# A change to a kernel

A Trainium2 kernel in raw Bass. Each change is traced through the code before it is run; then its result is given, and at the end why.

## The inputs

From the reference program:

~~~python
kernel_name = 'mk_perceiver_d1_seqx_r2_05b1f0'
~~~

The reference program's inputs, by name, type and shape:

~~~text
x: float32 [32, 32, 512]
ctx_1024: float32 [32, 257, 512]
mask_1x1xSxS2_ik0: int32 [1, 1, 32, 257]
L0_xattn_W_q: float32 [512, 512]
L0_xattn_b_q: float32 [512]
L0_xattn_W_k: float32 [512, 512]
L0_xattn_b_k: float32 [512]
L0_xattn_W_v: float32 [512, 512]
L0_xattn_b_v: float32 [512]
L0_xattn_W_o: float32 [512, 512]
L0_xattn_b_o: float32 [512]
L0_attn_Wq: float32 [512, 512]
L0_attn_Wk: float32 [512, 512]
L0_attn_Wv: float32 [512, 512]
L0_attn_Wg: float32 [512, 512]
L0_attn_bg: float32 [512]
L0_attn_Wo: float32 [512, 512]
L0_attn_bo: float32 [512]
L0_attn_ln_gamma: float32 [512]
L0_attn_ln_beta: float32 [512]
L0_ffn_W1: float32 [2048, 512]
L0_ffn_b1: float32 [2048]
L0_ffn_W2: float32 [512, 2048]
L0_ffn_b2: float32 [512]
~~~

## The kernel

This version passes the check below. Parts that the changes do not touch are left out, as marked.

~~~python
from contextlib import ExitStack
import numpy as np
import concourse.bass as bass
from concourse import mybir
ALU = mybir.AluOpType
ACT = mybir.ActivationFunctionType
AX_X = mybir.AxisListType.X
F32 = mybir.dt.float32
F32R = mybir.dt.float32r
BF16 = mybir.dt.bfloat16
I32 = mybir.dt.int32
RADD = bass.bass_isa.ReduceOp.add
P = 128
B, S, D = 32, 32, 512
KEYS = 257
KPAD = KEYS + 1
H, DH = 16, 32
C = D // P
HG = P // DH
T = B * S // P
SPT = P // S
FF = 2048
FC = FF // P
SCALE = float(DH) ** -0.5
MASKED = -(2.0 ** 100)
# ... lines 26 to 30 left out
def build_block(nc, x, ctx_t, last_t, mask, head_mask, ident, decay,
                w_xq, w_xk, w_xv, w_xo, w_q, w_k, w_v, w_g, w_o, w_1, w_2,
                b_xq, b_xk, b_xv, b_xo, b_g, b_o, gamma, beta, b_1, b_2, last_values, out):
    with ExitStack() as stack:
# ... lines 35 to 39 left out
        def sem(name):
            return stack.enter_context(nc.semaphore(name))
        K = 1024
        X = sb("X", [T, D], F32, 0)
        w1q = sb("w1q", [C, FF], BF16, 16 * K)
        w2q = sb("w2q", [FC, D], BF16, 32 * K)
        idf = sb("idf", [P], F32, 48 * K)
        idb = sb("idb", [P], BF16, 48 * K + 512)
# ... lines 48 to 55 left out
        x_norm, t_norm = norm_vectors("x", T), norm_vectors("t", 1)
        r_norm, y_norm = norm_vectors("r", 1), norm_vectors("y", 1)
        eps_ln, eps_retention = vec("eps_ln", [T]), vec("eps_retention", [1])
        minus_half, minus_one = vec("minus_half", [T]), vec("minus_one", [2])
        nmax, rowsum, rrow = vec("nmax", [C]), vec("rowsum", [C]), vec("rrow", [C])
        bxq, bxk, bxv = vec("bxq", [C]), vec("bxk", [C]), vec("bxv", [C])
        carrier = vec("carrier", [8])
        hmask = vec("hmask", [HG])
# ... lines 64 to 67 left out
        lastT = vec("lastT", [C, B])
        U = 51 * K
        assert small_at <= U
        R = U + 80 * K
        END = 229344 - BASE
        wk, wv = pair("wk", [C, D], U), pair("wv", [C, D], U + 16 * K)
        qT = pair("qT", [C, B * S], U + 32 * K)
        OT = sb("OT", [C, B * S], F32, U + 64 * K)
        row_xo = sb("row_xo", [D], F32, U + 64 * K)
        xT, wxq = pair("xT", [C, B * S], R), pair("wxq", [C, D], R + 32 * K)
        stage = [sb(f"stage{i}", [C, D], F32, R + 48 * K + 8 * K * i) for i in range(2)]
        xn = sb("xn", [2, D], F32, R + 64 * K)
        vlast = sb("vlast", [D], F32, R + 68 * K)
        ctxs = [pair("ctx0", [C, KPAD], R), pair("ctx1", [C, KPAD], R + 8256)]
        kT = pair("kT", [C, KPAD], R + 16512)
        at = R + 24768
        vals = sb("vals", [2, 2, D], F32, at)
        qbd = [pair("qbd0", [C, HG, S], at + 8 * K), pair("qbd1", [C, HG, S], at + 12 * K)]
        pT = sb("pT", [2, C, P], F32, at + 16 * K)
        last_part, o_sb = sb("last_part", [C, DH], F32, at + 20 * K), sb("o_sb", [C, DH], F32, at + 20 * K + 512)
        mbias = sb("mbias", [KEYS], F32, at + 22 * K)
        assert at + 22 * K + 4 * KEYS <= R + 48 * K
        at = R + 64 * K
        probs = sb("probs", [C, KEYS], F32, at)
        mask_i = sb("mask_i", [KEYS], I32, at + 6208 + 4128)
        mbias_early = sb("mbias_early", [KEYS], F32, at + 6208 + 4128 + 1056)
        raw = sb("raw", [C, KPAD], F32, at + 6208)
        v_last = [sb(f"v_last{i}", [C, DH], F32, at + 4160 + 512 * i) for i in range(2)]
        assert at + 6208 + 4128 + 1056 + 4 * KEYS <= END
        wxo = pair("wxo", [C, D], U + 48 * K)
        oT = pair("oT", [C, B * S], R)
        wt = {n: pair("w" + n, [C, D], U + 16 * K * m) for m, n in enumerate("qkvgo")}
        dec = sb("dec", [HG, C, P], F32, R + 32 * K)
        row_b1 = sb("row_b1", [FF], F32, R + 40 * K)
        row_gamma, row_beta, row_bg, row_bo, row_b2 = (
            sb(f"row_{n}", [D], F32, R + 64 * K + 2 * K * m) for m, n in enumerate(("gamma", "beta", "bg", "bo", "b2")))
        tn, rT_sb = sb("tn", [D], F32, R), sb("rT_sb", [C, P], F32, R)
        tT = pair("tT", [C, P], R + 2 * K)
        q_sb, k_sb = sb("q_sb", [D], F32, R + 6 * K), sb("k_sb", [D], F32, R + 8 * K)
        tqT, tkT = sb("tqT", [C, P], F32, R + 10 * K), sb("tkT", [C, P], F32, R + 12 * K)
        gT = pair("gT", [C, P], R + 10 * K)
        v_sb, z_sb, th_sb = (sb(n, [D], F32, R + (14 + 2 * m) * K) for m, n in enumerate(("v_sb", "z_sb", "th_sb")))
        s_sb = sb("s_sb", [HG, C, P], F32, R + 20 * K)
        r_sb, y_sb = sb("r_sb", [D], F32, R + 28 * K), sb("y_sb", [D], F32, R + 30 * K)
        h_sb, hq = sb("h_sb", [FF], F32, R + 48 * K), sb("hq", [FF], BF16, R + 56 * K)
        hqT = sb("hqT", [FC, P], BF16, R + 60 * K)
        yq, yqT = sb("yq", [D], BF16, R + 74 * K), sb("yqT", [C, P], BF16, R + 75 * K)
# ... lines 115 to 121 stand in the diff
        x_stats, x_moments, x_veps, x_rstd = sem("x_stats"), sem("x_moments"), sem("x_veps"), sem("x_rstd")
        x_scaled, x_turned, xT_high, xT_low = sem("x_scaled"), sem("x_turned"), sem("xT_high"), sem("xT_low")
        last_projected, last_kept, last_stored = sem("last_projected"), sem("last_kept"), sem("last_stored")
        q_projected, q_high, q_low = sem("q_projected"), sem("q_high"), sem("q_low")
        context_landed, context_high, context_split = sem("context_landed"), sem("context_high"), sem("context_split")
        last_landed, heads_spread = [sem("last0_landed"), sem("last1_landed")], sem("heads_spread")
        keys_projected, keys_high, keys_low = sem("keys_projected"), sem("keys_high"), sem("keys_low")
        values_projected, values_kept = sem("values_projected"), sem("values_kept")
        scores_ready, scores_masked, exps_ready = sem("scores_ready"), sem("scores_masked"), sem("exps_ready")
        sums_inverted, probs_ready = sem("sums_inverted"), sem("probs_ready")
        probs_turned, probs_kept = sem("probs_turned"), sem("probs_kept")
        last_weighed, mixed, mixed_kept = sem("last_weighed"), sem("mixed"), sem("mixed_kept")
        mixed_turned, OT_kept = sem("mixed_turned"), sem("OT_kept")
        ffn_landed = [sem("ffn0_landed"), sem("ffn1_landed")]
        ffn_summed, ffn_step, ffn_scaled = sem("ffn_summed"), sem("ffn_step"), sem("ffn_scaled")
        o_high, o_low, o_projected, o_added = sem("o_high"), sem("o_low"), sem("o_projected"), sem("o_added")
        rows_landed = sem("rows_landed")
        t_stats, t_moments, t_veps, t_rstd = sem("t_stats"), sem("t_moments"), sem("t_veps"), sem("t_rstd")
        t_scaled, t_turned, tT_high, tT_low = sem("t_scaled"), sem("t_turned"), sem("tT_high"), sem("tT_low")
        t_projected, qkv_kept = sem("t_projected"), sem("qkv_kept")
        gates_biased, tanh_ready, gates_ready = sem("gates_biased"), sem("tanh_ready"), sem("gates_ready")
        qk_turned, tqT_kept, tkT_kept = sem("qk_turned"), sem("tqT_kept"), sem("tkT_kept")
        s_ready, s_decayed, retained = sem("s_ready"), sem("s_decayed"), sem("retained")
        rT_kept, r_turned = sem("rT_kept"), sem("r_turned")
        r_stats, r_moments, r_veps, r_rstd = sem("r_stats"), sem("r_moments"), sem("r_veps"), sem("r_rstd")
        r_scaled, r_shifted, r_gated = sem("r_scaled"), sem("r_shifted"), sem("r_gated")
        g_turned, gT_high, gT_low = sem("g_turned"), sem("gT_high"), sem("gT_low")
        r_projected, r_added, t_rebiased = sem("r_projected"), sem("r_added"), sem("t_rebiased")
        y_stats, y_moments, y_veps, y_rstd = sem("y_stats"), sem("y_moments"), sem("y_veps"), sem("y_rstd")
        y_scaled, y_step, y_rounded, y_ready = sem("y_scaled"), sem("y_step"), sem("y_rounded"), sem("y_ready")
        y_turned, yT_kept = sem("y_turned"), sem("yT_kept")
        hidden, h_biased, h_active = sem("hidden"), sem("h_biased"), sem("h_active")
        h_step, h_rounded, h_ready = sem("h_step"), sem("h_rounded"), sem("h_ready")
        h_turned, hT_kept = sem("h_turned"), sem("hT_kept")
        ffn_projected, ffn_biased, out_ready, stored = (
            sem("ffn_projected"), sem("ffn_biased"), sem("out_ready"), sem("stored"))
        block = stack.enter_context(nc.Block())
        def later(n):
            return not isinstance(n, int) or n >= 1
        def hold(dve, place, signal, value):
            dve.wait_ge(signal, value)
            dve.memset(carrier[:, place:place + 1], 0.0)
        def chunked(w):
            return w.rearrange("(c p) n -> p c n", p=P)
        def product(pe, to, left, right):
            for c in range(C):
                for i, j in ((0, 0), (0, 1), (1, 0)):
                    last = pe.matmul(to, left(i, c), right(j, c), start=(c == 0 and i + j == 0),
                                     stop=(c == C - 1 and i == 1))
# ... lines 171 to 177 stand in the diff
        tail_rows = [(dec[:, :, :, :], decay), (row_b1[:, :], b_1.unsqueeze(0).broadcast_to([P, FF]))]
        tail_rows += [(r[:, :], v.unsqueeze(0).broadcast_to([P, D])) for r, v in (
            (row_gamma, gamma), (row_beta, beta), (row_bg, b_g), (row_bo, b_o), (row_b2, b_2))]
        def staged_ready(eng, n):
            eng.wait_ge(stage_landed[n % 2], 16 * (n // 2 + 1))
        QKVG_BANK = (0, 1, 3, 2)
        S_BANK = (5, 6, 3, 1)
        UP_BANK = (5, 6, 3, 4)
        @block.sync
        def _(sp):
            def load_weight(n):
                if n >= 2:
                    sp.wait_ge(weights_low, n - 1)
# ... lines 191 to 198 stand in the diff
            sp.dma_start(raw[:, :, 0:KEYS], ctx_t[:, :, 0, :].rearrange("c p k -> p c k")).then_inc(context_landed, 16)
            sp.wait_ge(last_kept, 1)
            sp.dma_start(last_values, vlast[0:B, :].rearrange("b (j w) -> b j w", j=HG)).then_inc(last_stored, 16)
            sp.wait_ge(last_stored, 16)
            def load_last(b, par):
                sp.dma_start(v_last[par][:, :, :],
                             last_values[bass.ds(b, 1), :, :].rearrange("b j w -> (b j) w").unsqueeze(1).broadcast_to(
                                 [HG, S, C * DH])).then_inc(last_landed[par], 16)
            load_last(0, 0)
            def load(b, par):
                sp.wait_ge(context_split, b)
                sp.dma_start(raw[:, :, 0:KEYS],
                             ctx_t[:, :, bass.ds(b, 1), :].rearrange("c p b k -> p c (b k)")).then_inc(context_landed, 16)
                if later(b - 1):
                    sp.wait_ge(last_weighed, b - 1)
                load_last(b, par)
            load(1, 1)
            with sp.Fori(1, B // 2) as i:
                load(2 * i, 0)
                load(2 * i + 1, 1)
            sp.wait_ge(ffn_step, 24)
            for n in range(3, 5):
                load_weight(n)
            sp.wait_ge(OT_kept, B)
            for dst, src in tail_rows:
                sp.dma_start(dst, src).then_inc(rows_landed, 16)
            for n in range(5, len(staged_weights)):
                load_weight(n)
            with sp.Fori(0, T) as t:
                sp.wait_ge(out_ready, t + 1)
                sp.dma_start(out[bass.ds(t * P, P), :], X[:, bass.ds(t, 1), :].rearrange("p t d -> p (t d)")).then_inc(stored, 16)
# ... lines 230 to 255 stand in the diff
                for m in range(C):
                    if m == 0 and later(b):
                        pe.wait_ge(keys_low, 4 * b)
                    if m in (1, 2) and later(b):
                        pe.wait_ge(values_kept, 2 * b - 2 + m)
                    if m == 3:
                        pe.wait_ge(keys_low, 4 * b + 1)
                    product(pe, bank[m % 3][:, 0:KPAD], lambda i, c: wk[i][:, c, m * P:(m + 1) * P],
                            lambda j, c: ctxs[par][j][:, c, :]).then_inc(keys_projected, 1)
            def project_values(b, par, half):
                pe.wait_ge(keys_low, 4 * b + 2 + half)
                product(pe, bank[1 + half][:, :], lambda i, c: ctxs[par][i][:, c, half * P:(half + 1) * P],
                        lambda j, c: wv[j][:, c, :]).then_inc(values_projected, 1)
            def score(b, par):
# ... lines 270 to 273 left out
                for g in range(C):
                    for i, j in ((0, 0), (0, 1), (1, 0)):
                        last = pe.matmul(bank[4 + g][:, 0:KPAD], qbd[par][i][:, g, :, :].rearrange("p j q -> p (j q)"),
                                         kT[j][:, g, :], start=(i + j == 0), stop=(i == 1))
                    last.then_inc(scores_ready, 1)
            def turn(b):
                pe.wait_ge(probs_ready, 4 * b + 4)
                for half in range(2):
                    for g in range(C):
                        last = pe.transpose(bank[4 + half][:, g * P:(g + 1) * P],
                                            probs[:, g, half * P:(half + 1) * P], idf[:, :])
                    last.then_inc(probs_turned, 1)
            def mix(b, par):
# ... lines 287 to 290 left out
                for g in range(C):
                    for half in range(2):
                        for j in range(HG):
                            h = HG * g + j
                            last = pe.matmul(bank[3][DH * j:DH * (j + 1), g * DH:(g + 1) * DH],
                                             pT[:, half, g, j * S:(j + 1) * S], vals[:, par, half, h * DH:(h + 1) * DH],
                                             start=(half == 0), stop=(half == 1))
                last.then_inc(mixed, 1)
            def turn_mixed(b):
                pe.wait_ge(mixed_kept, b + 1)
                pe.transpose(bank[3][:, P:2 * P], o_sb[:, :, :].rearrange("p g w -> p (g w)"), idf[:, :]).then_inc(mixed_turned, 1)
# ... lines 302 to 314 left out
            with pe.Fori(1, B // 2) as i:
                sequence(2 * i, 0)
                sequence(2 * i + 1, 1)
            turn_mixed(B - 2)
            turn(B - 1)
            mix(B - 1, 1)
            turn_mixed(B - 1)
            pe.wait_ge(weights_low, 4)
            pe.wait_ge(o_low, C)
            for t in range(T):
                if t >= 2:
                    pe.wait_ge(o_added, t - 1)
                product(pe, bank[t % 2][:, :], lambda i, c: oT[i][:, c, t * P:(t + 1) * P],
                        lambda j, c: wxo[j][:, c, :]).then_inc(o_projected, 1)
            pe.wait_ge(o_added, T)
            pe.wait_ge(weights_low, len(staged_weights))
            def turn_tokens(t):
# ... lines 332 to 334 left out
                for c in range(C):
                    last = pe.transpose(bank[2][:, c * P:(c + 1) * P], tn[:, c * P:(c + 1) * P], idf[:, :])
                last.then_inc(t_turned, 1)
            def project_tokens(t, n, ffn=True):
# ... lines 339 to 348 left out
                product(pe, bank[QKVG_BANK[n]][:, :], lambda i, c: tT[i][:, c, :],
                        lambda j, c: wt["qkvg"[n]][j][:, c, :]).then_inc(t_projected, 1)
            def turn_queries_keys(t):
                for n, source in enumerate((q_sb, k_sb)):
                    pe.wait_ge(qkv_kept, 3 * t + 1 + n)
                    for c in range(C):
                        last = pe.transpose(bank[n][:, c * P:(c + 1) * P], source[:, c * P:(c + 1) * P], idf[:, :])
                    last.then_inc(qk_turned, 1)
            def retention_scores(t):
                pe.wait_ge(tqT_kept, t + 1)
                pe.wait_ge(tkT_kept, t + 1)
                for j in range(HG):
                    if j == 2:
                        pe.wait_ge(qkv_kept, 3 * t + 3)
                    rows = slice(DH * j, DH * (j + 1))
# ... lines 364 to 367 left out
            def retain(t, ffn=True):
                if ffn:
                    pe.wait_ge(ffn_biased, t - 1)
                for j in range(HG):
                    pe.wait_ge(s_decayed, 4 * t + j + 1)
                    for g in range(C):
                        h = HG * g + j
# ... lines 375 to 377 left out
            def turn_retained(t):
                pe.wait_ge(rT_kept, t + 1)
                for c in range(C):
                    last = pe.transpose(bank[7][:, c * P:(c + 1) * P], rT_sb[:, c, :], idf[:, :])
                last.then_inc(r_turned, 1)
            def turn_gated(t):
                pe.wait_ge(r_gated, t + 1)
                for c in range(C):
                    last = pe.transpose(bank[2][:, c * P:(c + 1) * P], r_sb[:, c * P:(c + 1) * P], idf[:, :])
                last.then_inc(g_turned, 1)
            def project_gated(t, ffn=True):
# ... lines 389 to 391 left out
                product(pe, bank[4][:, :], lambda i, c: gT[i][:, c, :],
                        lambda j, c: wt["o"][j][:, c, :]).then_inc(r_projected, 1)
            def turn_quantised(t):
                pe.wait_ge(y_ready, t + 1)
                for c in range(C):
                    last = pe.transpose(bank_b[0][:, c * P:(c + 1) * P], yq[:, c * P:(c + 1) * P], idb[:, :])
# ... lines 398 to 405 left out
            def turn_hidden(t):
                for half in range(2):
                    pe.wait_ge(h_ready, 2 * t + 1 + half)
                    for c in range(FC // 2):
                        f = half * FC // 2 + c
                        last = pe.transpose(bank_b[5 + half][:, c * P:(c + 1) * P], hq[:, f * P:(f + 1) * P], idb[:, :])
# ... lines 412 to 445 left out
                    feed_up(t - 1, (0, 1))
                if front:
                    turn_retained(t)
                if back:
                    feed_up(t - 1, (2, 3))
            turn_tokens(0)
            tail(0, back=False, down=False)
            tail(1, down=False)
            with pe.Fori(2, T - 1) as t:
                tail(t)
            tail(T - 1, more=False)
            tail(T, front=False, more=False)
# ... lines 458 to 484 stand in the diff
                               bias=bxk[:, m:m + 1]).then_inc(keys_high, 1)
            def exponentiate(b, g):
                act.wait_ge(scores_masked, 4 * b + g + 1)
                act.activation(probs[:, g, :], probs[:, g, :], ACT.Exp, bias=nmax[:, g:g + 1], scale=-1.0,
                               accum_out=rowsum[:, g:g + 1]).then_inc(exps_ready, 1)
            def keep_values(b, par, half):
                act.wait_ge(values_projected, 2 * b + half + 1)
                act.activation(vals[:, par, half, :], bank[1 + half][:, :], ACT.Copy).then_inc(values_kept, 1)
            def keep_turned(b):
                for half in range(2):
                    act.wait_ge(probs_turned, 2 * b + half + 1)
                    act.activation(pT[:, half, :, :], bank[4 + half][:, :].rearrange("p (g n) -> p g n", g=C), ACT.Copy).then_inc(probs_kept, 1)
            def keep_output(b):
                act.wait_ge(mixed_turned, b + 1)
                act.activation(OT[:, :, bass.ds(b * S, S)], bank[3][:, P:2 * P].rearrange("p (j q) -> p j q", j=HG),
                               ACT.Copy).then_inc(OT_kept, 1)
# ... lines 501 to 528 left out
            with act.Fori(C + 1, B // 2) as i:
                sequence(2 * i, 0)
                sequence(2 * i + 1, 1)
            keep_output(B - 2)
            for g in range(C):
                exponentiate(B - 1, g)
            act.wait_ge(q_low, 2 * C)
            act.wait_ge(heads_spread, 2 * B)
            split_weight(3)
            keep_turned(B - 1)
            keep_output(B - 1)
            act.wait_ge(OT_kept, B)
            for g in range(C):
                act.activation(oT[0][:, g, :], OT[:, g, :], ACT.Identity, bias=bxv[:, g:g + 1]).then_inc(o_high, 1)
            for n in range(4, len(staged_weights)):
# ... lines 544 to 547 left out
                split_weight(n)
            def tokens_high(t):
                act.wait_ge(t_turned, t + 1)
                act.activation(tT[0][:, :, :], bank[2][:, :].rearrange("p (c n) -> p c n", c=C), ACT.Copy).then_inc(tT_high, 1)
            def keep_projected(t, n):
                act.wait_ge(t_projected, 4 * t + n + 1)
                act.activation((q_sb, k_sb, v_sb)[n][:, :], bank[QKVG_BANK[n]][:, :], ACT.Copy).then_inc(qkv_kept, 1)
            def keep_queries_keys(t):
                for n, (to, kept) in enumerate(((tqT, tqT_kept), (tkT, tkT_kept))):
                    act.wait_ge(qk_turned, 2 * t + n + 1)
                    act.activation(to[:, :, :], bank[n][:, :].rearrange("p (c n) -> p c n", c=C), ACT.Copy).then_inc(kept, 1)
            def activate_hidden(t):
                for n in range(4):
                    act.wait_ge(h_biased, 4 * t + n + 1)
                    part = h_sb[:, n * 512:(n + 1) * 512]
                    act.activation(part, part, ACT.Gelu).then_inc(h_active, 1)
            def tail(t, front=True, back=True, down=True, more=True):
# ... lines 565 to 569 left out
                if back:
                    act.wait_ge(g_turned, t)
                    act.activation(gT[0][:, :, :], bank[2][:, :].rearrange("p (c n) -> p c n", c=C), ACT.Copy,
# ... lines 573 to 575 left out
                if down:
                    for half in range(2):
                        act.wait_ge(h_turned, 2 * (t - 2) + half + 1)
                        act.activation(hqT[:, half * FC // 2:(half + 1) * FC // 2, :],
                                       bank_b[5 + half][:, :].rearrange("p (c n) -> p c n", n=P), ACT.Copy).then_inc(hT_kept, 1)
# ... lines 581 to 586 left out
                if back:
                    act.wait_ge(y_turned, t)
                    act.activation(yqT[:, :, :], bank_b[0][:, 0:D].rearrange("p (c n) -> p c n", c=C), ACT.Copy).then_inc(yT_kept, 1)
                if front:
                    act.wait_ge(retained, t + 1)
                    act.activation(rT_sb[:, :, :], bank[7][:, :].rearrange("p (g n) -> p g n", g=C), ACT.Copy).then_inc(rT_kept, 1)
# ... lines 593 to 597 left out
            tail(T - 1, more=False)
            tail(T, front=False, more=False)
            tail(T + 1, front=False, back=False, more=False)
        @block.gpsimd
        def _(pool):
            pool.memset(minus_half[:, :], -0.5).then_inc(exponents_set, 1)
            pool.memset(minus_one[:, :], -1.0).then_inc(exponents_set, 1)
            pool.memset(eps_ln[:, :], ATT_EPS).then_inc(exponents_set, 1)
            pool.memset(eps_retention[:, :], RET_EPS).then_inc(exponents_set, 1)
            pool.wait_ge(exponents_set, 4)
            def invert_deviation(norm, eps, n, n_moments, moments, veps, rstd, t):
                _, mom, ve, rs = norm
                pool.wait_ge(moments, n_moments)
# ... lines 611 to 617 stand in the diff
                               ALU.add).then_inc(residual_biased, 1)
            pool.wait_ge(q_low, 2 * C)
            def spread_heads(b, par):
                if later(b - 1):
                    pool.wait_ge(scores_ready, 4 * (b - 1))
                for i in range(2):
                    source = qT[i][:, :, bass.ds(b * S, S)].bitcast(F32).unsqueeze(2).broadcast_to([P, C, HG, S])
                    pool.tensor_tensor(qbd[par][i][:, :, :, :], source,
                                       hmask[:, :].unsqueeze(1).unsqueeze(3).broadcast_to([P, C, HG, S]),
                                       ALU.mult).then_inc(heads_spread, 1)
            w1_chunks = [w_1[c * P:(c + 1) * P, :] for c in range(C)]
            w2_chunks = [w_2[c * 512:(c + 1) * 512, :].rearrange("(f p) d -> p f d", p=P) for c in range(C)]
            chunks = (w1_chunks + w2_chunks) * 2
# ... lines 631 to 639 left out
            def scale_weights():
                steps = (
# ... lines 642 to 644 left out
                    lambda: pool.tensor_scalar(w_scale[:, :], w_total[:, :], 1.0 / (FF * D), QUANT_EPS, ALU.mult, ALU.max),
# ... lines 646 to 649 left out
            def quantise_chunk(n, between):
                m = n - 8
                chunk_ready(n)
                at = flat[n % 2]
                to = w1q[:, m, :] if m < C else w2q[:, 4 * (m - C):4 * (m - C + 1), :].rearrange("p f d -> p (f d)")
                pool.tensor_scalar(at, at, w_inv[:, m // C:m // C + 1], ROUND, ALU.mult, ALU.add).then_inc(ffn_step, 1)
                pool.wait_ge(ffn_step, 3 * m + 1)
                pool.tensor_scalar(at, at, ROUND, 1.0, ALU.subtract, ALU.min).then_inc(ffn_step, 1)
                pool.wait_ge(ffn_step, 3 * m + 2)
                between()
                pool.tensor_scalar(to, at, -1.0, None, ALU.max).then_inc(ffn_step, 1)
                pool.wait_ge(ffn_step, 3 * m + 3)
                if n + 2 < 16:
                    load_chunk(n + 2)
            spread_heads(0, 0)
            spread_heads(1, 1)
            pool.wait_ge(weights_low, 3)
            load_chunk(0)
            load_chunk(1)
            for n in range(8):
                spread_heads(2 + n, n % 2)
                pass_chunk(n)
            scale_weights()
            for n in range(8, 16):
                spread_heads(2 * n - 6, 0)
                quantise_chunk(n, lambda: spread_heads(2 * n - 5, 1))
            with pool.Fori(13, B // 2) as i:
                spread_heads(2 * i, 0)
                spread_heads(2 * i + 1, 1)
            def add_bias(t):
                pool.wait_ge(t_scaled, t + 1)
                at = X[:, bass.ds(t, 1), :].rearrange("p t d -> p (t d)")
                pool.tensor_tensor(at, at, row_bo[:, :], ALU.add).then_inc(t_rebiased, 1)
            def deviations(t):
                invert_deviation(t_norm, eps_ln, 1, t + 2, t_moments, t_veps, t_rstd, t + 1)
                add_bias(t + 1)
                invert_deviation(y_norm, eps_ln, 1, t, y_moments, y_veps, y_rstd, t - 1)
                invert_deviation(r_norm, eps_retention, 1, t + 1, r_moments, r_veps, r_rstd, t)
            invert_deviation(t_norm, eps_ln, 1, 1, t_moments, t_veps, t_rstd, 0)
            pool.wait_ge(rows_landed, 16 * len(tail_rows))
            add_bias(0)
            invert_deviation(t_norm, eps_ln, 1, 2, t_moments, t_veps, t_rstd, 1)
            add_bias(1)
            invert_deviation(r_norm, eps_retention, 1, 1, r_moments, r_veps, r_rstd, 0)
            with pool.Fori(1, T - 1) as t:
                deviations(t)
            invert_deviation(y_norm, eps_ln, 1, T - 1, y_moments, y_veps, y_rstd, T - 2)
            invert_deviation(r_norm, eps_retention, 1, T, r_moments, r_veps, r_rstd, T - 1)
            invert_deviation(y_norm, eps_ln, 1, T, y_moments, y_veps, y_rstd, T - 1)
        @block.vector
        def _(dve):
            def split_weight(n):
                dve.wait_ge(weights_high, n + 1)
# ... lines 703 to 742 stand in the diff
            def split_context(b, par):
                dve.wait_ge(context_landed, 16 * b + 16)
                if later(b - 1):
                    dve.wait_ge(values_projected, 2 * (b - 1))
                high, low = ctxs[par]
                dve.tensor_copy(high[:, :, :], raw[:, :, :]).then_inc(context_high, 1)
                dve.wait_ge(context_high, b + 1)
                dve.tensor_tensor(low[:, :, :], raw[:, :, :], high[:, :, :].bitcast(F32),
                                  ALU.subtract).then_inc(context_split, 1)
            def mask_scores(b, g):
                if g == 0 and later(b):
                    hold(dve, 5, last_weighed, b)
                hold(dve, g, scores_ready, 4 * b + g + 1)
                dve.tensor_tensor_reduce(out=probs[:, g, :], in0=bank[4 + g][:, 0:KEYS], in1=mbias[:, :], scale=-SCALE,
                                         scalar=BIG, op0=ALU.add, op1=ALU.min,
                                         accum_out=nmax[:, g:g + 1]).then_inc(scores_masked, 1)
            def keep_keys_low(b, m):
                dve.wait_ge(keys_high, 4 * b + m + 1)
                dve.scalar_tensor_tensor(out=kT[1][:, m, :], in0=bank[m % 3][:, 0:KPAD], scalar=bxk[:, m:m + 1],
                                         in1=kT[0][:, m, :].bitcast(F32), op0=ALU.add, op1=ALU.subtract).then_inc(keys_low, 1)
            def invert_sums(b, pair_):
                dve.wait_ge(exps_ready, 4 * b + 2 * pair_ + 2)
                part = slice(2 * pair_, 2 * pair_ + 2)
                dve.reciprocal(rrow[:, part], rowsum[:, part]).then_inc(sums_inverted, 1)
            def normalise(b, g):
                dve.wait_ge(sums_inverted, 2 * b + g // 2 + 1)
                dve.tensor_scalar(probs[:, g, :], probs[:, g, :], rrow[:, g:g + 1], None, ALU.mult).then_inc(probs_ready, 1)
            def weigh_last(b, par, nth):
# ... lines 771 to 774 left out
                dve.tensor_tensor(last_part[:, :, :], v_last[par][:, :, :],
                                  probs[:, :, KEYS - 1:KEYS].broadcast_to([P, C, DH]), ALU.mult).then_inc(last_weighed, 1)
# ... lines 777 to 812 left out
            with dve.Fori(1, B // 2 - 1) as i:
                sequence(2 * i, 0, i)
                sequence(2 * i + 1, 1, i)
            sequence(B - 2, 0, B // 2 - 1)
            sequence(B - 1, 1, B // 2 - 1, more=False)
            for g in range(C):
                mask_scores(B - 1, g)
            softmax(B - 1)
            split_weight(3)
            weigh_last(B - 1, 1, B // 2 - 1)
            keep_mixed(B - 1)
            for g in range(C):
                dve.wait_ge(o_high, g + 1)
                dve.scalar_tensor_tensor(out=oT[1][:, g, :], in0=OT[:, g, :], scalar=bxv[:, g:g + 1],
                                         in1=oT[0][:, g, :].bitcast(F32), op0=ALU.add, op1=ALU.subtract).then_inc(o_low, 1)
            split_weight(4)
            for t in range(T):
                dve.wait_ge(o_projected, t + 1)
                dve.tensor_tensor(X[:, t, :], X[:, t, :], bank[t % 2][:, :], ALU.add).then_inc(o_added, 1)
                if t in (2, 4):
                    split_weight(5 + (t - 2) // 2)
            split_weight(7)
            split_weight(8)
            dve.wait_ge(rows_landed, 16 * len(tail_rows))
            dve.wait_ge(o_added, T)
            def tile(t):
                return X[:, bass.ds(t, 1), :].rearrange("p t d -> p (t d)")
            def moments_of(source, norm, stats, moments, n, place):
                dve.bn_stats(norm[0][:, 0, :], source).then_inc(stats, 1)
                hold(dve, place, stats, n)
                dve.bn_aggr(norm[1][:, 0, :], norm[0][:, 0, :]).then_inc(moments, 1)
            def normalise_tokens(t):
                moments_of(tile(t), t_norm, t_stats, t_moments, t + 1, 4)
                dve.wait_ge(t_rstd, t + 1)
                dve.tensor_scalar(tn[:, :], tile(t), t_norm[1][:, 0, 0:1], t_norm[3][:, 0:1],
                                  ALU.subtract, ALU.mult).then_inc(t_scaled, 1)
            def tokens_low(t):
                dve.wait_ge(tT_high, t + 1)
                dve.tensor_tensor(tT[1][:, :, :], bank[2][:, :].rearrange("p (c n) -> p c n", c=C),
                                  tT[0][:, :, :].bitcast(F32), ALU.subtract).then_inc(tT_low, 1)
            def quantiser(scales, step, n, weight):
                dve.wait_ge(step, 4 * n + 1)
                dve.tensor_scalar(scales[:, 1:2], scales[:, 0:1], QUANT_EPS, 1.0 / QB, ALU.max, ALU.mult).then_inc(step, 1)
                dve.wait_ge(step, 4 * n + 2)
                dve.reciprocal(scales[:, 2:3], scales[:, 1:2]).then_inc(step, 1)
                dve.tensor_scalar(scales[:, 3:4], scales[:, 1:2], w_scale[:, weight:weight + 1], None, ALU.mult).then_inc(step, 1)
                dve.wait_ge(step, 4 * n + 4)
            def quantise_tokens(t, between=None):
# ... lines 861 to 864 left out
                dve.tensor_scalar(y_sb[:, :], tile(t), y_norm[1][:, 0, 0:1], y_norm[3][:, 0:1],
                                  ALU.subtract, ALU.mult).then_inc(y_scaled, 1)
# ... lines 867 to 869 left out
                dve.tensor_scalar(y_sb[:, :], y_sb[:, :], y_quant[:, 2:3], ROUND, ALU.mult, ALU.add).then_inc(y_rounded, 1)
                dve.wait_ge(y_rounded, t + 1)
                dve.tensor_scalar(yq[:, :], y_sb[:, :], ROUND, QB, ALU.subtract, ALU.min).then_inc(y_ready, 1)
            def bias_hidden(t, n):
                part = slice(n * 512, (n + 1) * 512)
                dve.wait_ge(hidden, 4 * t + n + 1)
                dve.scalar_tensor_tensor(out=h_sb[:, part], in0=bank[UP_BANK[n]][:, :], scalar=y_quant[:, 3:4],
                                         in1=row_b1[:, part], op0=ALU.mult, op1=ALU.add).then_inc(h_biased, 1)
# ... lines 878 to 880 left out
            def finish_gate(t):
                dve.wait_ge(tanh_ready, t + 1)
                dve.scalar_tensor_tensor(out=z_sb[:, :], in0=th_sb[:, :], scalar=1.0, in1=z_sb[:, :],
                                         op0=ALU.add, op1=ALU.mult).then_inc(gates_ready, 1)
            def decay_scores(t):
                for j in range(HG):
                    dve.wait_ge(s_ready, 4 * t + j + 1)
                    dve.tensor_tensor(s_sb[:, j, :, :], bank[S_BANK[j]][:, :].rearrange("p (c n) -> p c n", c=C),
                                      dec[:, j, :, :], ALU.mult).then_inc(s_decayed, 1)
# ... lines 890 to 893 left out
            def quantise_hidden(t, half):
                part = slice(half * FF // 2, (half + 1) * FF // 2)
                dve.tensor_scalar(h_sb[:, part], h_sb[:, part], h_quant[:, 2:3], ROUND, ALU.mult, ALU.add).then_inc(h_rounded, 1)
                dve.wait_ge(h_rounded, 2 * t + half + 1)
                dve.tensor_scalar(hq[:, part], h_sb[:, part], ROUND, QB, ALU.subtract, ALU.min).then_inc(h_ready, 1)
            def scale_retained(t):
# ... lines 900 to 902 left out
                dve.scalar_tensor_tensor(out=r_sb[:, :], in0=bank[7][:, :], scalar=r_norm[1][:, 0, 0:1],
                                         in1=row_gamma[:, :], op0=ALU.subtract, op1=ALU.mult).then_inc(r_scaled, 1)
            def gate_retained(t):
                dve.wait_ge(r_rstd, t + 1)
                dve.wait_ge(r_scaled, t + 1)
                dve.scalar_tensor_tensor(out=r_sb[:, :], in0=r_sb[:, :], scalar=r_norm[3][:, 0:1],
                                         in1=row_beta[:, :], op0=ALU.mult, op1=ALU.add).then_inc(r_shifted, 1)
                dve.wait_ge(r_shifted, t + 1)
                dve.wait_ge(gates_ready, t + 1)
                dve.tensor_tensor(r_sb[:, :], r_sb[:, :], z_sb[:, :], ALU.mult).then_inc(r_gated, 1)
            def add_forward(t):
                part = h_sb[:, 0:D]
                dve.wait_ge(ffn_projected, t + 1)
                dve.scalar_tensor_tensor(out=part, in0=bank[7][:, :], scalar=h_quant[:, 3:4],
                                         in1=row_b2[:, :], op0=ALU.mult, op1=ALU.add).then_inc(ffn_biased, 1)
                dve.wait_ge(ffn_biased, t + 1)
                dve.tensor_tensor(tile(t), tile(t), part, ALU.add).then_inc(out_ready, 1)
                dve.wait_ge(out_ready, t + 1)
            def gated_low(t):
                dve.wait_ge(gT_high, t + 1)
                dve.scalar_tensor_tensor(out=gT[1][:, :, :], in0=bank[2][:, :].rearrange("p (c n) -> p c n", c=C),
                                         scalar=0.5, in1=gT[0][:, :, :].bitcast(F32), op0=ALU.mult,
                                         op1=ALU.subtract).then_inc(gT_low, 1)
# ... lines 926 to 969 left out
def shape_constants():
    ident = np.eye(P, dtype=np.float32)
    head_mask = np.repeat(np.eye(HG, dtype=np.float32), DH, axis=0)
# ... lines 973 to 976 left out
    decay = decay.reshape(C, HG, P, P).transpose(2, 1, 0, 3)
    return ident, head_mask, np.ascontiguousarray(decay.astype(np.float32))
def layout(inputs):
    f = {n: np.asarray(a) for n, a in inputs.items()}
    ident, head_mask, decay = shape_constants()
    ctx = f["ctx_1024"]
    def by_place(a):
        return a.reshape(C, HG, DH, -1).transpose(1, 0, 2, 3).reshape(D, -1)
    turned = ctx.transpose(2, 0, 1).reshape(C, P, B, KEYS)
    arrays = {
        "x": f["x"].reshape(B * S, D), "ctx_t": turned, "last_t": turned[:, :, :, KEYS - 1],
        "mask": f["mask_1x1xSxS2_ik0"].reshape(S, KEYS), "head_mask": head_mask, "ident": ident, "decay": decay,
# ... lines 989 to 991 left out
        "b_xq": f["L0_xattn_b_q"].reshape(C, P).T, "b_xk": f["L0_xattn_b_k"].reshape(C, P).T,
        "b_xv": by_place(f["L0_xattn_b_v"]).reshape(C, P).T, "b_xo": f["L0_xattn_b_o"], "b_g": f["L0_attn_bg"],
# ... lines 994 to 997 left out
def kernel(**inputs):
# ... lines 999 to 1004 left out
    last_values = nc.dram_tensor("last_values", (B, HG, C * DH), F32, kind="Internal").ap()
    out = nc.dram_tensor("out", (B * S, D), F32, kind="ExternalOutput").ap()
    build_block(nc, last_values=last_values, out=out, **args)
    r = run_bass_kernel_spmd(nc, [{f"in_{n}": a for n, a in arrays.items()}], core_ids=[0])
    return r.results[0]["out"].reshape(B, S, D)
~~~

## The check

Each version is built for the chip and then run in the instruction-level simulator with its race detector on. The run must end, and the outputs must be finite and agree with the reference within bounds. A version can fail by a data race, a semaphore race, a deadlock, NaN or inf, wrong values, a read of memory that it has not written, or a refusal by the build. The simulator fills memory that was never written with NaN and refuses most reads of bytes that still belong to an earlier tile.

## Change 1, to the kernel above

~~~diff
--- before.py
+++ after.py
@@ -115,7 +115,8 @@
         assert R + 76 * K <= END
         bank = [stack.enter_context(nc.psum_tensor(f"bank{i}", [P, 512], F32)) for i in range(8)]
         bank_b = {i: bank[i][:, :].bitcast(BF16) for i in (0, 5, 6)}
-        x_landed, small_landed = sem("x_landed"), sem("small_landed")
+        x_landed, ident_landed, small_landed = (
+            [sem(f"x{k}_landed") for k in range(T // 2)], sem("ident_landed"), sem("small_landed"))
         stage_landed = [sem("stage0_landed"), sem("stage1_landed")]
         weights_high, weights_low = sem("weights_high"), sem("weights_low")
         inputs_set, exponents_set, residual_biased = sem("inputs_set"), sem("exponents_set"), sem("residual_biased")
@@ -171,7 +172,7 @@
             return last
         staged_weights = [(w_xq, wxq), (w_xk, wk), (w_xv, wv), (w_xo, wxo)] + [
             (w, wt[n]) for w, n in ((w_q, "q"), (w_k, "k"), (w_v, "v"), (w_g, "g"), (w_o, "o"))]
-        small = [(idf[:, :], ident), (bxq[:, :], b_xq), (bxk[:, :], b_xk), (bxv[:, :], b_xv),
+        small = [(bxq[:, :], b_xq), (bxk[:, :], b_xk), (bxv[:, :], b_xv),
                  (hmask[:, :], head_mask), (lastT[:, :, :], last_t.rearrange("c p b -> p c b")),
                  (row_xo[:, :], b_xo.unsqueeze(0).broadcast_to([P, D]))]
         small += [(mask_i[S * j:S * (j + 1), :], mask) for j in range(HG)]
@@ -191,8 +192,14 @@
                     if n == 4:
                         sp.wait_ge(last_projected, 1)
                 sp.dma_start(stage[n % 2][:, :, :], chunked(staged_weights[n][0])).then_inc(stage_landed[n % 2], 16)
-            sp.dma_start(X[:, :, :], x.rearrange("(t p) d -> p t d", p=P)).then_inc(x_landed, 16)
+            def load_tokens(k):
+                part = slice(2 * k, 2 * k + 2)
+                sp.dma_start(X[:, part, :], x.rearrange("(t p) d -> p t d", p=P)[:, part, :]).then_inc(x_landed[k], 16)
+            load_tokens(0)
+            load_tokens(1)
             load_weight(0)
+            load_tokens(2)
+            load_tokens(3)
             load_weight(1)
             load_weight(2)
             sp.wait_ge(inputs_set, 2)
@@ -230,26 +237,37 @@
             sp.wait_ge(stored, 16 * T)
         @block.tensor
         def _(pe):
-            pe.wait_ge(small_landed, 16 * len(small))
-            for t in range(T):
+            def turn_x(t):
                 pe.wait_ge(x_scaled, t + 1)
                 if t >= 2:
                     pe.wait_ge(xT_low, t - 1)
                 for c in range(C):
                     last = pe.transpose(bank[t % 2][:, c * P:(c + 1) * P], xn[:, t % 2, c * P:(c + 1) * P], idf[:, :])
                 last.then_inc(x_turned, 1)
+            def project_queries(n):
+                half, g = n // C, n % C
+                if g == 0:
+                    pe.wait_ge(xT_low, (half + 1) * C)
+                if n >= C:
+                    pe.wait_ge(q_low, n - C + 1)
+                product(pe, bank[4 + n % 4][:, :], lambda i, c: wxq[i][:, c, g * P:(g + 1) * P],
+                        lambda j, c: xT[j][:, c, half * 512:(half + 1) * 512]).then_inc(q_projected, 1)
+            pe.wait_ge(ident_landed, 16)
+            for t in range(C):
+                turn_x(t)
+            pe.wait_ge(weights_low, 1)
+            for k in range(2):
+                project_queries(2 * k)
+                project_queries(2 * k + 1)
+                turn_x(4 + 2 * k)
+                turn_x(5 + 2 * k)
+            pe.wait_ge(small_landed, 16 * len(small))
+            for n in range(C, 2 * C):
+                project_queries(n)
             staged_ready(pe, 2)
             for c in range(C):
                 last = pe.matmul(bank[2][0:B, :], lastT[:, c, :], stage[0][:, c, :], start=(c == 0), stop=(c == C - 1))
             last.then_inc(last_projected, 1)
-            pe.wait_ge(weights_low, 1)
-            pe.wait_ge(xT_low, T)
-            for n in range(2 * C):
-                half, g = n // C, n % C
-                if n >= C:
-                    pe.wait_ge(q_low, n - C + 1)
-                product(pe, bank[4 + n % 4][:, :], lambda i, c: wxq[i][:, c, g * P:(g + 1) * P],
-                        lambda j, c: xT[j][:, c, half * 512:(half + 1) * 512]).then_inc(q_projected, 1)
             pe.wait_ge(weights_low, 3)
             def project_keys(b, par):
                 pe.wait_ge(context_split, b + 1)
@@ -458,27 +476,39 @@
             tail(T + 1, front=False, back=False, more=False)
         @block.scalar
         def _(act):
+            act.dma_start(idf[:, :], ident).then_inc(ident_landed, 16)
             for dst, src in small:
                 act.dma_start(dst, src).then_inc(small_landed, 16)
             def split_weight(n):
                 staged_ready(act, n)
                 act.activation(staged_weights[n][1][0][:, :, :], stage[n % 2][:, :, :], ACT.Copy).then_inc(weights_high, 1)
-            split_weight(0)
-            split_weight(1)
-            act.wait_ge(small_landed, 16 * len(small))
-            for t in range(T):
+            def x_high(t):
                 act.wait_ge(x_turned, t + 1)
                 act.activation(xT[0][:, :, t * P:(t + 1) * P], bank[t % 2][:, :].rearrange("p (c n) -> p c n", c=C),
                                ACT.Copy).then_inc(xT_high, 1)
-            split_weight(2)
-            act.wait_ge(last_projected, 1)
-            act.activation(vlast[0:B, :].rearrange("b (j g w) -> b g j w", j=HG, g=C),
-                           bank[2][0:B, :].rearrange("b (g j w) -> b g j w", g=C, j=HG), ACT.Copy).then_inc(last_kept, 1)
-            for n in range(2 * C):
+            def queries_high(n):
                 half, g = n // C, n % C
                 act.wait_ge(q_projected, n + 1)
                 act.activation(qT[0][:, g, half * 512:(half + 1) * 512], bank[4 + n % 4][:, :], ACT.Identity,
                                bias=bxq[:, g:g + 1]).then_inc(q_high, 1)
+            for t in range(C):
+                x_high(t)
+                if t == 1:
+                    split_weight(0)
+            act.wait_ge(small_landed, 16 * len(small))
+            for k in range(2):
+                queries_high(2 * k)
+                queries_high(2 * k + 1)
+                x_high(4 + 2 * k)
+                x_high(5 + 2 * k)
+            split_weight(1)
+            for n in range(C, 2 * C):
+                if n == 6:
+                    split_weight(2)
+                queries_high(n)
+            act.wait_ge(last_projected, 1)
+            act.activation(vlast[0:B, :].rearrange("b (j g w) -> b g j w", j=HG, g=C),
+                           bank[2][0:B, :].rearrange("b (g j w) -> b g j w", g=C, j=HG), ACT.Copy).then_inc(last_kept, 1)
             def keep_keys(b, m):
                 act.wait_ge(keys_projected, 4 * b + m + 1)
                 act.activation(kT[0][:, m, :], bank[m % 3][:, 0:KPAD], ACT.Identity,
@@ -611,7 +641,9 @@
                 pool.tensor_tensor(ve[:, 0:n], mom[:, 0:n, 1], eps[:, 0:n], ALU.add).then_inc(veps, 1)
                 pool.wait_ge(veps, t + 1)
                 pool.tensor_tensor(rs[:, 0:n], ve[:, 0:n], minus_half[:, 0:n], ALU.pow).then_inc(rstd, 1)
-            invert_deviation(x_norm, eps_ln, T, T, x_moments, x_veps, x_rstd, 0)
+            for k in range(T // 2):
+                part = [v[:, 2 * k:2 * k + 2] for v in x_norm]
+                invert_deviation(part, eps_ln, 2, 2 * k + 2, x_moments, x_veps, x_rstd, k)
             pool.wait_ge(small_landed, 16 * len(small))
             pool.wait_ge(x_scaled, T)
             pool.tensor_tensor(X[:, :, :], X[:, :, :], row_xo[:, :].unsqueeze(1).broadcast_to([P, T, D]),
@@ -703,40 +735,67 @@
                 high, low = staged_weights[n][1]
                 dve.tensor_tensor(low[:, :, :], stage[n % 2][:, :, :], high[:, :, :].bitcast(F32),
                                   ALU.subtract).then_inc(weights_low, 1)
-            dve.memset(raw[:, :, KEYS:KPAD], 0.0).then_inc(inputs_set, 1)
-            dve.wait_ge(small_landed, 16 * len(small))
-            dve.tensor_scalar(mbias_early[:, :], mask_i[:, :], 0, MASKED, ALU.is_equal, ALU.mult).then_inc(inputs_set, 1)
-            dve.tensor_copy(idb[:, :], idf[:, :]).then_inc(inputs_set, 1)
-            dve.wait_ge(x_landed, 16)
-            for t in range(T):
-                dve.bn_stats(x_norm[0][:, t, :], X[:, t, :]).then_inc(x_stats, 1)
-            for t in range(T):
-                dve.wait_ge(x_stats, t + 1)
-                dve.bn_aggr(x_norm[1][:, t, :], x_norm[0][:, t, :]).then_inc(x_moments, 1)
-            split_weight(0)
-            dve.wait_ge(x_moments, T)
-            dve.wait_ge(x_rstd, 1)
-            def turned_low(t):
+            def measure_x(k):
+                dve.wait_ge(x_landed[k], 16)
+                for t in (2 * k, 2 * k + 1):
+                    dve.bn_stats(x_norm[0][:, t, :], X[:, t, :]).then_inc(x_stats, 1)
+                for t in (2 * k, 2 * k + 1):
+                    dve.wait_ge(x_stats, t + 1)
+                    dve.bn_aggr(x_norm[1][:, t, :], x_norm[0][:, t, :]).then_inc(x_moments, 1)
+            def scale_x(t):
+                dve.wait_ge(x_rstd, t // 2 + 1)
+                dve.wait_ge(x_moments, t + 1)
+                if t >= 2:
+                    dve.wait_ge(x_turned, t - 1)
+                dve.tensor_scalar(xn[:, t % 2, :], X[:, t, :], x_norm[1][:, t, 0:1], x_norm[3][:, t:t + 1],
+                                  ALU.subtract, ALU.mult).then_inc(x_scaled, 1)
+            def x_low(t):
                 dve.wait_ge(xT_high, t + 1)
                 part = (slice(None), slice(None), slice(t * P, (t + 1) * P))
                 dve.tensor_tensor(xT[1][part], bank[t % 2][:, :].rearrange("p (c n) -> p c n", c=C),
                                   xT[0][part].bitcast(F32), ALU.subtract).then_inc(xT_low, 1)
-            for t in range(T):
-                if t >= 2:
-                    dve.wait_ge(x_turned, t - 1)
-                dve.tensor_scalar(xn[:, t % 2, :], X[:, t, :], x_norm[1][:, t, 0:1], x_norm[3][:, t:t + 1],
-                                  ALU.subtract, ALU.mult).then_inc(x_scaled, 1)
-                if t >= 1:
-                    turned_low(t - 1)
-            turned_low(T - 1)
-            split_weight(1)
-            split_weight(2)
-            for n in range(2 * C):
+            def queries_low(n):
                 half, g = n // C, n % C
                 dve.wait_ge(q_high, n + 1)
                 part = (slice(None), g, slice(half * 512, (half + 1) * 512))
                 dve.scalar_tensor_tensor(out=qT[1][part], in0=bank[4 + n % 4][:, :], scalar=bxq[:, g:g + 1],
                                          in1=qT[0][part].bitcast(F32), op0=ALU.add, op1=ALU.subtract).then_inc(q_low, 1)
+            dve.memset(raw[:, :, KEYS:KPAD], 0.0).then_inc(inputs_set, 1)
+            measure_x(0)
+            scale_x(0)
+            measure_x(1)
+            scale_x(1)
+            x_low(0)
+            scale_x(2)
+            x_low(1)
+            split_weight(0)
+            scale_x(3)
+            x_low(2)
+            x_low(3)
+            dve.wait_ge(small_landed, 16 * len(small))
+            dve.wait_ge(ident_landed, 16)
+            dve.tensor_scalar(mbias_early[:, :], mask_i[:, :], 0, MASKED, ALU.is_equal, ALU.mult).then_inc(inputs_set, 1)
+            dve.tensor_copy(idb[:, :], idf[:, :]).then_inc(inputs_set, 1)
+            measure_x(2)
+            measure_x(3)
+            scale_x(4)
+            scale_x(5)
+            queries_low(0)
+            queries_low(1)
+            x_low(4)
+            scale_x(6)
+            x_low(5)
+            scale_x(7)
+            queries_low(2)
+            queries_low(3)
+            x_low(6)
+            x_low(7)
+            split_weight(1)
+            queries_low(4)
+            queries_low(5)
+            split_weight(2)
+            queries_low(6)
+            queries_low(7)
             dve.tensor_copy(mbias[:, :], mbias_early[:, :]).then_inc(inputs_set, 1)
             dve.wait_ge(inputs_set, 4)
             dve.wait_ge(residual_biased, 1)
~~~

### Trace

1. Hunks in order.
 - Semaphores: `x_landed` becomes four (one per token pair); `ident_landed` is new.
 - `small`: loses `idf`.
 - sync: `X` is loaded in four parts around `load_weight(0)`.
 - tensor: `turn_x` (banks 0, 1) and `project_queries` (banks 4 to 7) are interleaved; the last-token product into `bank[2]` moves after all queries.
 - scalar: `idf` gets its own DMA; `x_high`, `queries_high` and splits are interleaved; the `vlast` copy out of `bank[2]` moves behind `queries_high(7)`.
 - gpsimd: deviations are inverted per pair through slices of `x_norm`.
 - vector: `measure_x`, `scale_x`, `x_low`, `queries_low` and splits are interleaved.

2. Loads of `X`. Does each read meet its own part? `measure_x(k)` waits `x_landed[k]` at 16 and reads tokens 2k and 2k+1, exactly `part = slice(2 * k, 2 * k + 2)`. Each semaphore has one DMA, so the Trainium skill's warning in its DMA page about two in-flight DMAs sharing a count does not bite. The residual add on gpsimd waits `x_scaled` T, which follows all four.

3. `idf` and `small`. tensor waits `ident_landed` 16 before its first transpose; vector waits it before `tensor_copy(idb...)`. The `len(small)` waits follow the shorter list. Readers of `bxq`, `mask_i`, `row_xo` and `lastT` all sit behind `small_landed`: scalar before `queries_high(0)`, vector before `mbias_early` and `queries_low(0)`, gpsimd before the residual, tensor before `lastT` is read.

4. Deviations. For k = 0, gpsimd waits `x_moments` 2, works on columns 0:2, waits `x_veps` 1 and raises `x_rstd` to 1. For k = 3 it waits 8 moments and reaches 4. `scale_x(t)` waits `t // 2 + 1`: 1 for t = 0, 4 for t = 7; it also waits `x_moments` t+1, covering the mean operand. The sliced operands keep widths of 2 and stay in SBUF. Columns of different pairs are disjoint.

5. Slots `xn` and banks 0, 1. `scale_x(2)` waits `x_turned` 1, so transpose 0 has read slot 0. `turn_x(4)` waits `xT_low` 3, so `x_low(2)` has left bank 0, and `x_low(2)` itself waited for `xT_high` 3. `turn_x(7)` waits 6. All three engines are chained per bank.

6. Banks 4 to 7. `project_queries(4)` waits `q_low` 1 before rewriting bank 4; n = 7 waits 4. `xT_low` is awaited at 4 for half 0 and 8 for half 1. `weights_low` 1 covers `wxq`. No overlap of engines remains here.

7. Can the new order stall? Vector passes `scale_x(2)` after transpose 0, then `x_low(1)`, then `split_weight(0)`, for which scalar has finished `x_high(1)`. `scale_x(3)` needs only transpose 1. Tensor then runs transpose 3 and queries 0, 1. Vector issues scales 4 and 5 before `queries_low(0)`, so transposes 4 and 5 find `x_scaled` 6. `scale_x(7)` needs `x_turned` 6, issued before queries 2 and 3. `x_low(6)` follows `queries_low(3)`, and scalar uses the same order. `load_weight(2)` needs `weights_low` 1, reached early, so `split_weight(2)` finds its stage. No cycle.

8. The moved last-token product. Tensor writes `bank[2]`, raises `last_projected`; scalar now does, after `queries_high(7)`, `act.wait_ge(last_projected, 1)` and the copy from `bank[2][0:B, :]` into `vlast`, raising `last_kept`. Who next touches bank 2? `project_keys(0)`: `bank[m % 3][:, 0:KPAD]` with m = 2. Its guard `if m in (1, 2) and later(b)` is false for b = 0, and the `keys_low` wait comes only at m = 3.

9. What orders scalar's copy before that product? Tensor waits `weights_low` 3, which follows scalar's `split_weight(2)`, issued before `queries_high(6)` and so ahead of the copy. It waits `context_split` 1, from vector. Vector gets there through `queries_low(7)`, whose `q_high` 8 also precedes the copy now. `inputs_set` 4 and `residual_biased` 1 do not involve it. `context_landed` 16 comes from the first `raw` load, which sync issues before `sp.wait_ge(last_kept, 1)`. In the old order the copy preceded all `queries_high`, so `q_high` carried it to tensor; that link is gone.

10. Could anything else carry it? `keys_high` follows the copy on scalar, but tensor waits on its consequence only at m = 3. The printed `last_kept` waiter is sync alone. The start-up calls in the sequence phase on tensor and vector (within lines 302 to 314 and 777 to 812) are left out, so a wait there on `last_stored` cannot be excluded. `probs` ends 16 bytes into `vlast` (4112 against 4096), so the passing code must order its `probs` writes behind the store somewhere unseen; that place may come after the first keys.

11. Kind of failure. A tensor write and a scalar read on one bank and quadrant with no ordering can be what the Trainium skill's PSUM page calls a collision, to be guarded by semaphore. In time, the context load and split probably give scalar a long lead, so values would likely be right; a race detector judging order would still object.

12. Neighbours of `vlast`. The store waits `last_kept`, and `load_last` waits `last_stored`, so the later copy only delays them. `stage[0]` is reloaded at n = 4 behind `last_projected`.

13. Weighing: loads, deviations, slots, query banks and progress close. The one open place is bank 2 between the `vlast` copy and the third key product of sequence 0, where printed waits give no order. The forecast is a data race, tempered by the unseen start-up lines.

Verdict before the run: it fails with a data race (chance of passing: 35 in 100).

### Result

The version failed with a data race.

~~~text
RaceCondition: Single-core race (core 0)
WRITE(stage0_103) without proper synchronization with prior op READ(stage0_103) which is PE instruction #129, but this WRITE is only synchronized with PE instructions through #128. The current op is SDMA packets on SWDGE queue 0 (qPoolDynamic) engines 0,1,2,3,4,5,6,7,8,9,10,11,12,13,14,15 (#0 on engine 0).
Prior Instruction I-427 :  PE Matmult wait:S[stage0_landed]>=32 out=[dt.float32@bank2_set:[[512, 32], [1, 512]]] in=[dt.float32@stage0_103_set:[[2048, 128], [1, 512]], dt.float32@lastT_90_set:[[128, 128], [1, 32]]] start_tensor_calc=True stop_tensor_calc=False tile_size=(128, 32) tile_position=(0, 0) 
Current Instruction I-2549 :  PL DMACopy wait:S[weights_low]>=3 out=[dt.float32@stage0_103_set:[[2048, 128], [1, 2048]]] in=[dt.float32@in_w_1_set:[[2048, 128], [1, 2048]]] queue=qPoolDynamic mode=Copy oob_is_err=True cce_op=AluOpType.bypass single_packet=False ant_dge_precooked=False  update:S[ffn0_landed]+=16
~~~

## Trying a fix

The message pairs PE instruction #129, the first matmul of the last-token product reading `stage0`, with gpsimd's DMA of `w_1` into `stage0`, issued by `load_chunk(0)`. That DMA waits `weights_low` 3, which of the reads of `stage[0]` covers the splits only, and gpsimd's earlier `q_low` 8 covers PE through #128, the last query product. Before the change the product preceded all queries, so `q_low` covered it; moving it behind `project_queries(7)` cut that link. Step 12 checked only the reload at n = 4. gpsimd must wait `last_projected` 1 before `load_chunk(0)`. The same slip stands at `bank[2]`, as steps 8 and 9 found: `project_keys(0)` may overwrite it during the `vlast` copy, so tensor must wait `last_kept` 1. Two waits keep the new order; moving the product back would undo it.

~~~diff
--- before.py
+++ after.py
@@ -270,4 +270,5 @@
             last.then_inc(last_projected, 1)
             pe.wait_ge(weights_low, 3)
+            pe.wait_ge(last_kept, 1)
             def project_keys(b, par):
                 pe.wait_ge(context_split, b + 1)
@@ -697,4 +698,5 @@
             spread_heads(1, 1)
             pool.wait_ge(weights_low, 3)
+            pool.wait_ge(last_projected, 1)
             load_chunk(0)
             load_chunk(1)
~~~

`last_projected` orders all four reads of `stage[0]` before the chunk load, and `last_kept` orders the copy before any key product. Each semaphore has one increment, so no count changes. Neither wait closes a cycle: the product and copy need nothing that gpsimd or tensor issues later. The remaining risk is the 16 bytes shared by `probs` and `vlast`, whose ordering likely rests on sync's unchanged `last_stored` wait. A pass is likely. Chance of passing: 88 in 100.

The patched version passed the check.

The run confirms that the two waits together pass the check; the patched version was not run on a chip. `last_projected` cures the `stage[0]` race. The `last_kept` wait was not tested alone, so it is not shown to be needed. It also holds back key products 0 and 1, although only m = 2 writes `bank[2]`, and gives up that overlap with the copy. The forecast's `last_stored` remark is a guess at left-out lines.

## Why change 1 failed

The rule, from message and code: when one engine or DMA overwrites a buffer that another engine reads, the write must be ordered after all the earlier reads, directly or through a chain of waits. A count that follows PE's work vouches for that work and for what PE issued before it, not for what PE issues later. Before change 1 the last-token product stood ahead of every query product, so gpsimd's `q_low` wait covered it. On a chip nothing orders the two either; Pool's two `spread_heads` after `q_low` 8 give PE a likely lead, so harm there is open (not run).

The trace in hindsight. The forecast of a data race was right. Its cause was not the one reported: it rested on `bank[2]`, while the message names `stage[0]`. Step 8 caught the right moved product but followed only its output.

Step 13, "The one open place is bank 2", is false: Pool's `load_chunk(0)` into `stage[0]` was open too. Step 12 looked only at the reload at n = 4. The definitions of `flat` and `load_chunk` are left out, though `sp.wait_ge(ffn_step, 24)` before `load_weight(3)` hints at the shared stage.

The bank 2 doubt is not settled: the failing run ended on the `stage[0]` race and its message reports no race on bank 2, and step 10 could not exclude a wait in left-out lines. The patched version orders that pair with its `last_kept` wait, so its pass does not tell whether the doubt was sound.

To carry over. When a read is moved later on its engine, list every later writer of the input buffer, DMAs from other queues included, and check that each one's waits still follow the read, as well as tracing the product's output.
